# Normalised attention with relative position terms, then a capacity-limited expert layer

A Trainium2 kernel in raw Bass, and a series of changes to it. Each change is traced through the code, then its result is given.

The first part loops over two images and four heads, and treats each head's 4096 query tokens in eight blocks of 512. The tensor engine forms score tiles in four `SP` banks, row-maximum halves (at the start of a head also in `SP`) and height terms in two `MX` banks, and value sums in `PV`. The scalar engine takes exponentials, the vector engine reduces maxima and forms low fp16 parts, and GpSimd shares the low parts and copies the height windows. The second part, `experts`, gathers each expert's tokens, splits the weights into 16 high and low pieces, runs two matrix layers and scatters the rows to the output. Counted semaphores order all of it; many start from an offset such as `START` or `NBUF`, so that first waits on empty buffers pass.

## The inputs

The reference program's inputs, by name, type and shape:

~~~text
x: float32 [2, 256, 64, 64]
L0_conv_qkv_w: float32 [768, 256]
L0_conv_height_rel: float32 [127, 64]
L0_conv_width_rel: float32 [127, 64]
L0_ffn_gate_w: float32 [256, 8]
L0_ffn_gate_b: float32 [8]
L0_ffn_w1: float32 [8, 256, 1024]
L0_ffn_b1: float32 [8, 1024]
L0_ffn_w2: float32 [8, 1024, 256]
L0_ffn_b2: float32 [8, 256]
~~~

## The kernel

This version passes the check below. Parts that the changes do not touch are left out, as marked.

~~~python
import concourse.bass as bass
from concourse import mybir
from contextlib import ExitStack
F32 = mybir.dt.float32
F16 = mybir.dt.float16
I32 = mybir.dt.int32
U32 = mybir.dt.uint32
ALU = mybir.AluOpType
ACT = mybir.ActivationFunctionType
AX = mybir.AxisListType
P = 128
BATCH, C, SIDE = 2, 256, 64
TOK = SIDE * SIDE
HEADS, DH = 4, 64
KC = C // P
NT = TOK // P
QB = 512
NB = TOK // QB
SUB = QB // P
ROWS = QB // SIDE
UNITS = TOK // (2 * P)
NBUF = 4
VW = 2 * DH + 1
WIN = 2 * SIDE - 1
WINP = SIDE - 1 + P
EXPERTS, FF, CAP = 8, 1024, 1280
TT = BATCH * NT
ST = CAP // P
SLOTS = EXPERTS * CAP
KF = FF // P
NONE = 1 << 20
CHUNKS = [(0, 4), (4, 3), (7, 3)]
S16 = 16.0
QK = S16 * DH ** -0.5
SHIFT = 7.0
POOL_UNITS = UNITS // 4
VEC_UNITS = UNITS - POOL_UNITS
HALVES = 2 * UNITS
AHEAD = 8
U_CHAIN = 12
def halves_in(u, more, more2):
    if u < U_CHAIN:
        return [(1, AHEAD + 2 * u + i) for i in range(2)] if more else []
    return [(2, k) for k in {12: (), 13: (0, 1), 14: (2, 3, 4), 15: (5, 6, 7)}[u]] if more2 else []
def by_pool(u):
    return u % 4 == 3
def vec_index(u):
    return u - (u + 1) // 4
assert VEC_UNITS % 2 == 0
assert AHEAD + 2 * U_CHAIN == HALVES and UNITS == 16
SG = 8
NSG = NT // SG
NG4 = 4
START = 1
def wait_apart(eng, sem, count, passed):
    eng.wait_ge(sem, count)
    eng.sem_inc(passed, 1)
def attention_and_norm(nc, ctx, xt, whead, wv, hrt, wrt, onehots, ident_h, utri, iota_e, gate_w, gate_b, t_dram, xn_dram,
                       slot_tab, out):
    def sb(name, shape, dt):
        return ctx.enter_context(nc.sbuf_tensor(name, shape, dt))
    def sem(name):
        return ctx.enter_context(nc.semaphore(name))
    XN = sb("XN", [P, KC, TOK], F32)
    T = sb("T", [P, NT, C], F32)
    V = sb("V", [P, HEADS, NT, VW + 1], F16)
    VS = sb("VS", [P, NT, VW + 1], F16)
    QA = sb("QA", [P, TOK], F16)
    QBf = sb("QBf", [P, TOK], F16)
    QC = [sb(f"QC{i}", [P, TOK], F16) for i in range(2)]
    KA = sb("KA", [P, TOK], F16)
    KB = sb("KB", [P, TOK], F16)
    KCC = sb("KCC", [P, TOK], F16)
    PH = sb("PH", [P, NBUF, 2, QB], F16)
    PL = sb("PL", [P, NBUF, 2, QB], F16)
    PF = sb("PF", [P, 2, 2, QB], F32)
    PFP = sb("PFP", [P, 2, QB], F32)
    WH = sb("WH", [P, KC, 2 * DH], F32)
    WV = sb("WV", [P, KC, HEADS * DH], F32)
    RELH = sb("RELH", [DH, 2, WINP], F16)
    RELL = sb("RELL", [DH, 2, WINP], F16)
    G = sb("G", [P, SUB, SIDE], F32)
    G2 = sb("G2", [P, SUB, SIDE], F32)
    MROW = sb("MROW", [P, SUB], F32)
    MNEG = sb("MNEG", [P, SUB], F32)
    DIAG = sb("DIAG", [P, SUB, P], F16)
    IDH = sb("IDH", [P, P], F16)
    IDF = sb("IDF", [P, P], F32)
    ONEH = sb("ONEH", [P, P], F16)
    WB = sb("WB", [DH, 2, 2 * P], F16)
    QS = sb("QS", [DH, 2, QB], F16)
    PVS = sb("PVS", [P, SUB, VW], F32)
    PVR = sb("PVR", [P, SUB], F32)
    PVO = G2
    EPS6 = sb("EPS6", [P, 1], F32)
    EPS5 = sb("EPS5", [P, 1], F32)
    MV = sb("MV", [P, NT, 2], F32)
    RSTD = sb("RSTD", [P, NT], F32)
    RSTD2 = sb("RSTD2", [P, NT], F32)
    PLF = PL[:].rearrange("p a b n -> p (a b n)").bitcast(F32)
    XNT = QBf[:].bitcast(F32).rearrange("p (a c) -> p a c", a=2 * NG4)
    REL = PLF[0:DH, 0:2 * WINP].rearrange("p (a w) -> p a w", a=2)
    XTT = PLF[:, 2 * C:6 * C].rearrange("p (a c) -> p a c", a=4)
    STAT = PLF[:, 6 * C:6 * C + 6 * NT].rearrange("p (t s) -> p t s", s=6)
    GW = sb("GW", [P, KC, EXPERTS], F32)
    SP = ctx.enter_context(nc.psum_tensor("SP", [P, 4, 512], F32))
    MX = ctx.enter_context(nc.psum_tensor("MX", [P, 2, 512], F32))
    PV = ctx.enter_context(nc.psum_tensor("PV", [P, 2, 512], F32))
    def value_bank(i):
        return MX[:, i % 2, :] if i % 4 < 2 else PV[:, i % 2, :]
    def pair_banks(k):
        i = (k // 2) % 3
        return SP[:, 2 * i:2 * i + 2, :] if i < 2 else MX[:]
    def ahead_banks(k):
        i = (k // 2) % 2
        return SP[:, 2 * i:2 * i + 2, :]
    UT = sb("UT", [P, P], F32)
    ONE = sb("ONE", [P, P], F32)
    GB = sb("GB", [P, EXPERTS], F32)
    IE = sb("IE", [P, EXPERTS], F32)
    IDS = sb("IDS", [P, TT], I32)
    LG = sb("LG", [P, NT, EXPERTS], F32)
    CNT = sb("CNT", [P, EXPERTS], F32)
    ONES_T = sb("ONES_T", [P, NT], F32)
    SCAT = sb("SCAT", [P, NT], I32)
    IDW = sb("IDW", [P, NT, 2], I32)
    EMPTY = PH[:].rearrange("p a b n -> p (a b n)").bitcast(I32)[:, 0:2 * SLOTS // P]
    PFF = PF[:].rearrange("p a b n -> p (a b n)")
    EX, CA, OH, TOTS, POS = (PFF[:, i * NT * EXPERTS:(i + 1) * NT * EXPERTS].rearrange("p (t e) -> p t e", e=EXPERTS)
                             for i in range(5))
    CUM = PFF[:, 5 * NT * EXPERTS:6 * NT * EXPERTS].rearrange("p (e t) -> p e t", e=EXPERTS)
    RTAB = sb("RTAB", [P, 10, NT], F32)
    RNAMES = ("max", "sum", "prob", "code", "pos", "kept", "rel", "rel2", "slot", "w")
    def R_(name):
        return RTAB[:, RNAMES.index(name), :]
# ... lines 136 to 192 left out
    NCONST = 11
    with nc.Block() as block:
        @block.sync
        def _(sp):
            sp.dma_start(REL[:, 0, 0:WIN], hrt).then_inc(s_const, 16)
            sp.dma_start(REL[:, 1, 0:WIN], wrt).then_inc(s_const, 16)
            sp.dma_start(WV[:], wv.rearrange("(k p) n -> p k n", p=P)).then_inc(s_const, 16)
            sp.dma_start(KA[DH:P, :], onehots[0]).then_inc(s_const, 16)
            sp.dma_start(KB[DH:P, :], onehots[0]).then_inc(s_const, 16)
            sp.dma_start(KCC[DH:P, :], onehots[1]).then_inc(s_const, 16)
            sp.dma_start(IDF[:], ident_h).then_inc(s_const, 16)
            sp.dma_start(GW[:], gate_w.rearrange("(k p) e -> p k e", p=P)).then_inc(s_const, 16)
            sp.dma_start(UT[:], utri).then_inc(s_const, 16)
            sp.dma_start(GB[:], gate_b.partition_broadcast(P)).then_inc(s_const, 16)
            sp.dma_start(IE[:], iota_e).then_inc(s_const, 16)
            sp.wait_ge(s_ones, 1)
            sp.dma_start(slot_tab.rearrange("(p t) w -> p (t w)", p=P), EMPTY).then_inc(s_zero, 16)
            with sp.Fori(0, BATCH) as b:
                wait_apart(sp, s_td, START + b * 32, s_passed)
                sp.wait_ge(s_lge, START + b)
                sp.dma_start(T[:], xt[bass.ds(b, 1)].rearrange("o (t p) c -> p (o t) c", p=P)).then_inc(s_t, 16)
                with sp.Fori(0, HEADS) as h:
                    sp.wait_ge(s_qkl, START + (b * HEADS + h) * NB)
                    sp.dma_start(WH[:], whead[bass.ds(h, 1)].rearrange("o (k p) n -> p (o k) n", p=P)).then_inc(s_wh, 16)
                sp.wait_ge(s_out, START + (b + 1) * (HEADS * NB))
                sp.dma_start(t_dram[bass.ds(b * NT, NT)].rearrange("t p c -> p t c"), T[:]).then_inc(s_td, 16)
                sp.dma_start(out[bass.ds(b * NT, NT)].rearrange("t p c -> p t c"), T[:]).then_inc(s_td, 16)
                for g in range(NT // NG4):
                    sp.wait_ge(s_tn, (b * 2 + 1) * NT + (g + 1) * NG4)
                    half = XNT[:, (g % 2) * NG4:(g % 2 + 1) * NG4, :]
                    sp.dma_start(xn_dram[bass.ds(b * NT + g * NG4, NG4)].rearrange("t p c -> p t c"), half)\
                      .then_inc(s_xd[g % 2], 16)
            sp.wait_ge(s_td, START + BATCH * 32)
            sp.wait_ge(s_zero, 16)
            for i in range(2):
                sp.wait_ge(s_xd[i], START + BATCH * (NT // NG4 // 2) * 16)
        @block.gpsimd
        def _(pool):
            nc.gpsimd.memset(ONEH[:], 1.0)
            nc.gpsimd.memset(REL[:, :, WIN:WINP], 0.0)
            nc.gpsimd.memset(EPS6[:], 1e-6)
            nc.gpsimd.memset(EPS5[:], 1e-5)
            nc.gpsimd.memset(V[:, :, :, DH:DH + 1], S16)
            nc.gpsimd.memset(ONE[:], 1.0)
            nc.gpsimd.memset(ONES_T[:], 1.0)
            nc.gpsimd.memset(CNT[:], 0.0)
            slots = EMPTY.rearrange("p (t w) -> p t w", w=2)
            nc.gpsimd.memset(slots[:, :, 1], 0)
            nc.gpsimd.memset(slots[:, :, 0], NONE).then_inc(s_ones, 1)
            nc.gpsimd.iota(IDS[:], [[P, TT]], channel_multiplier=1).then_inc(s_ids, 1)
            pool.wait_ge(s_zero, 16)
            with pool.Fori(0, BATCH) as b:
                def windows(h, n, j):
                    pool.wait_ge(s_rel, 3)
                    pool.wait_ge(s_dup, b * HEADS + h + 1)
                    wait_apart(pool, s_r, START + n, s_passed)
                    win = bass.ds(j * (-ROWS) + (SIDE - ROWS), 2 * SIDE)
                    nc.gpsimd.tensor_copy(WB[:, 0, 0:2 * SIDE], RELH[:, 0, win])
                    nc.gpsimd.tensor_copy(WB[:, 1, 0:2 * SIDE], RELL[:, 0, win])
                    nc.gpsimd.tensor_copy(QS[:, 0, :], QA[0:DH, bass.ds(j * QB, QB)])
                    nc.gpsimd.tensor_copy(QS[:, 1, :], QC[0][0:DH, bass.ds(j * QB, QB)]).then_inc(s_win, 1)
                def low_units(n, lo, hi):
                    for i in range(lo, hi):
                        wait_apart(pool, s_e, n * UNITS + 4 * i + 4 + NBUF, s_passed)
                        nc.gpsimd.tensor_tensor(PL[:, 3, :, :], PFP[:], PH[:, 3, :, :], ALU.subtract).then_inc(s_plp, 1)
                with pool.Fori(0, HEADS) as h:
                    n0 = (b * HEADS + h) * NB
                    windows(h, n0, 0)
                    with pool.Fori(0, NB - 1) as j:
                        low_units(n0 + j, 0, 2)
                        windows(h, n0 + j + 1, j + 1)
                        low_units(n0 + j, 2, POOL_UNITS)
                    low_units(n0 + NB - 1, 0, POOL_UNITS)
                wait_apart(pool, s_slots, START + b + 1, s_passed)
                for t in range(NT):
                    nc.gpsimd.indirect_dma_start(slot_tab, bass.IndirectOffsetOnAxis(ap=SCAT[:, t:t + 1], axis=0),
                                                 IDW[:, t, :], None, bounds_check=SLOTS - 1, oob_is_err=False)\
                      .then_inc(s_sc, 16)
                pool.wait_ge(s_sc, (b + 1) * (NT * 16))
                pool.sem_inc(s_scd, 1)
            pool.wait_ge(s_sc, TT * 16)
        @block.tensor
        def _(pe):
            mm = nc.tensor.matmul
            def cols(j, size=QB):
                return bass.ds(j * size, size)
            def scores(n, j, jq, u, buf_unit, halves=((), ())):
                bank = 2 * (buf_unit % 2)
                pe.wait_ge(s_e, n * UNITS + buf_unit + NBUF - 1)
                for i in range(2):
                    t = 2 * u + i
                    for d, k in halves[i]:
                        max_half(n + d, j + d, k)
                    out = SP[:, bank + i, :]
                    mm(out, KA[:, t * P:(t + 1) * P], QA[:, cols(jq)], start=True, stop=False)
                    mm(out, KB[:, t * P:(t + 1) * P], QBf[:, cols(jq)], start=False, stop=False)
                    last = mm(out, KCC[:, t * P:(t + 1) * P], QC[t // (NT // 2)][:, cols(jq)], start=False, stop=True)
                last.then_inc(s_s, 1)
            def add_values(n, u):
                if by_pool(u):
                    pe.wait_ge(s_plp, START + n * POOL_UNITS + u // 4 + 1)
                else:
                    pe.wait_ge(s_pl, n * VEC_UNITS + vec_index(u) + 1 + NBUF)
                if u == 0:
                    pe.wait_ge(s_pvs, START + n)
                for ns in range(SUB):
                    out = PV[:, ns // 2, (ns % 2) * VW:(ns % 2 + 1) * VW]
                    for i in range(2):
                        t = 2 * u + i
                        first = t == 0 and ns % 2 == 0
                        mm(out, PH[:, u % NBUF, i, ns * P:(ns + 1) * P], VS[:, t, 0:VW], start=first,
                           stop=False, skip_group_check=True)
                        last = mm(out[:, 0:DH + 1], PL[:, u % NBUF, i, ns * P:(ns + 1) * P], VS[:, t, 0:DH + 1], start=False,
                                  stop=(t == NT - 1), skip_group_check=True)
                last.then_inc(s_pv, 1)
            def max_half(n, j, k):
                pe.wait_ge(s_mxr, n * HALVES + k + 1)
                if k == 0:
                    pe.wait_ge(s_rhl, START + n)
                mm(MX[:, k % 2, :], QA[:, bass.ds(j * QB + (k // 8) * P, P)], KA[:, (k % 8) * QB:(k % 8 + 1) * QB],
                   start=True, stop=True).then_inc(s_mx, 1)
            def height_by_token(n):
                pe.wait_ge(s_mxr, (n + 1) * HALVES + 2)
                pe.wait_ge(s_win, n + 1)
                for ns in range(SUB):
                    win = ROWS - 2 - 2 * ns
                    last = mm(MX[:, 0, ns * (SIDE + 1):(ns + 1) * (SIDE + 1)], QS[:, 0, ns * P:(ns + 1) * P],
                              WB[:, 0, win:win + SIDE + 1], start=(ns == 0), stop=(ns == SUB - 1), skip_group_check=True)
                last.then_inc(s_rh, 1)
            def height_minus_max(n):
                pe.wait_ge(s_diag, START + n + 1)
                for ns in range(SUB):
                    mm(MX[:, 1, ns * P:(ns + 1) * P], ONEH[:], DIAG[:, ns, :], start=(ns == 0), stop=False,
                       skip_group_check=True)
                for r in range(ROWS):
                    hi, lo = (WB[:, i, ROWS - 1 - r:ROWS - 1 - r + SIDE] for i in range(2))
                    qh, ql = (QS[:, i, r * SIDE:(r + 1) * SIDE] for i in range(2))
                    out = MX[0:DH, 1, r * SIDE:(r + 1) * SIDE]
                    mm(out, hi, qh, start=False, stop=False, skip_group_check=True)
                    mm(out, lo, qh, start=False, stop=False, skip_group_check=True)
                    last = mm(out, hi, ql, start=False, stop=True, skip_group_check=True)
                last.then_inc(s_r, 1)
# ... lines 335 to 341 left out
            with pe.Fori(0, BATCH) as b:
# ... lines 343 to 364 left out
                with pe.Fori(0, HEADS) as h:
                    hh = b * HEADS + h
                    pe.wait_ge(s_wh, (hh + 1) * 16)
                    wait_apart(pe, s_e, hh * (NB * UNITS) + NBUF, s_passed)
                    for c in range(NB):
                        pe.wait_ge(s_qkl, START + hh * NB + max(c - 3, 0))
# ... lines 371 to 387 left out
                    n0 = hh * NB
                    pe.wait_ge(s_rhl, START + n0)
                    def max_pair(jj, k, banks):
                        for i in range(2):
                            last = mm(banks[:, i, :], QA[:, jj * QB + (k // 8) * P:jj * QB + (k // 8 + 1) * P],
                                      KA[:, (k % 8 + i) * QB:(k % 8 + i + 1) * QB], start=True, stop=True)
                        last.then_inc(s_mx, 2)
                    for k in range(0, HALVES, 2):
                        if k >= 6:
                            pe.wait_ge(s_mxr, n0 * HALVES + 2 + k - 4)
                        max_pair(0, k, pair_banks(k))
                    height_by_token(n0)
                    for k in range(0, AHEAD, 2):
                        if k == AHEAD - 2:
                            height_minus_max(n0)
                        if k >= 4:
                            pe.wait_ge(s_mxr, (n0 + 1) * HALVES + 2 + k - 2)
                        max_pair(1, k, ahead_banks(k))
                    pe.wait_ge(s_dup, hh + 1)
                    pe.wait_ge(s_rhl, START + n0 + 1)
                    scores(n0, 0, 0, 0, 0)
                    pe.wait_ge(s_mxr, (n0 + 1) * HALVES + 2 + AHEAD)
                    scores(n0, 0, 0, 1, 1)
                    def block_of(n, j, more, more2):
                        for u in range(UNITS):
                            now = halves_in(u, more, more2)
                            inner = ([], []) if u == U_CHAIN + 1 else (now[0:1], now[1:2])
                            if u == U_CHAIN and more:
                                height_by_token(n + 1)
                            if u < UNITS - 2:
                                scores(n, j, j, u + 2, u + 2, inner)
                            elif more:
                                if u == UNITS - 2:
                                    pe.wait_ge(s_rhl, START + n + 2)
                                scores(n, j, j + 1, u + 2 - UNITS, u + 2, inner)
                            for d, k in now[len(inner[0] + inner[1]):]:
                                max_half(n + d, j + d, k)
                            if u == U_CHAIN and more:
                                height_minus_max(n + 1)
                            add_values(n, u)
                    with pe.Fori(0, NB - 2) as j:
                        block_of(n0 + j, j, True, True)
                    block_of(n0 + NB - 2, NB - 2, True, False)
                    block_of(n0 + NB - 1, NB - 1, False, False)
                def logits(t):
# ... lines 433 to 445 left out
                mm(SP[:, 0, 0:NT * EXPERTS], UT[:], oh, start=True, stop=True)
                mm(SP[:, 1, 0:NT * EXPERTS], ONE[:], oh, start=True, stop=True).then_inc(s_cnt, 1)
        @block.scalar
        def _(act):
            A = nc.scalar.activation
            def exp_unit(n, buf_unit):
                w = n * UNITS + buf_unit
                act.wait_ge(s_s, w + 1)
                act.wait_ge(s_pv, w + 1)
                if by_pool(buf_unit):
                    wait_apart(act, s_plp, START + n * POOL_UNITS + buf_unit // 4, s_passed)
                    pf = PFP[:]
                else:
                    act.wait_ge(s_pl, n * VEC_UNITS + vec_index(buf_unit) + NBUF - 1)
                    pf = PF[:, vec_index(buf_unit) % 2, :, :]
                src = SP[:, 2 * (buf_unit % 2):2 * (buf_unit % 2) + 2, :]
                A(PH[:, buf_unit % NBUF, :, :], src, ACT.Exp, scale=1.0 / (S16 * S16))
                A(pf, src, ACT.Exp, scale=1.0 / (S16 * S16)).then_inc(s_e, 1)
            def height_high(n, j):
                wait_apart(act, s_r, START + n + 1, s_passed)
                for i in range(2):
                    last = A(QC[i][DH:DH + 32, bass.ds(j * QB, QB)], MX[32 * i:32 * i + 32, 1, :], ACT.Copy)
                last.then_inc(s_rhh, 1)
            def diagonal(n):
                act.wait_ge(s_rel, 3)
                act.wait_ge(s_r, START + n)
                wait_apart(act, s_mneg, n + 1, s_passed)
                for ns in range(SUB):
                    last = A(DIAG[:, ns, :], IDH[:], ACT.Copy, scale=MNEG[:, ns:ns + 1])
                last.then_inc(s_diag, 1)
# ... lines 476 to 480 left out
            with act.Fori(0, BATCH) as b:
# ... lines 482 to 493 left out
                for t in range(NT):
                    if t % SG == 0 and 0 < t < NT - SG:
                        root(0, t // SG + 1)
                    act.wait_ge(s_tx, b * (2 * NT) + t + 1)
                    A(XN[:, :, t * P:(t + 1) * P], SP[:, t % 4, 0:C].rearrange("p (k n) -> p k n", k=KC), ACT.Copy).then_inc(s_te, 1)
                    if t % 2 and t >= 5:
                        value_high((t - 5) // 2)
                value_high(NT // 2 - 2)
                value_high(NT // 2 - 1)
                with act.Fori(0, HEADS) as h:
                    hh = b * HEADS + h
                    for c in range(NB):
                        col = slice(c * QB, (c + 1) * QB)
                        act.wait_ge(s_qk, hh * NB + c + 1)
                        A(QA[0:DH, col], SP[0:DH, c % 4, :], ACT.Copy, scale=S16)
                        A(KA[0:DH, col], SP[DH:P, c % 4, :], ACT.Copy, scale=QK).then_inc(s_qkh, 1)
                    for g in range(NB):
                        act.wait_ge(s_rw, hh * NB + g + 1)
                        A(QA[DH:P, :].rearrange("p (h w) -> p w h", w=SIDE)[:, g * ROWS:(g + 1) * ROWS, :],
                          SP[0:DH, g % 4, :].rearrange("p (w h) -> p w h", w=ROWS), ACT.Copy).then_inc(s_rwh, 1)
                    n0 = hh * NB
                    A(VS[:, :, 0:VW], V[:, bass.ds(h, 1), :, 0:VW].rearrange("p o t v -> p (o t) v"), ACT.Copy)
# ... lines 516 to 519 left out
                    wait_apart(act, s_qkl, START + (hh + 1) * NB, s_passed)
                    A(QC[1][0:DH, :], QC[0][0:DH, :], ACT.Copy).then_inc(s_dup, 1)
                    diagonal(n0)
                    height_high(n0, 0)
                    exp_unit(n0, 0)
                    exp_unit(n0, 1)
                    def block_of(n, j, more):
                        for u in range(UNITS):
                            if u == U_CHAIN and more:
                                diagonal(n + 1)
                            if u < UNITS - 2 or more:
                                exp_unit(n, u + 2)
                            if u == U_CHAIN and more:
                                height_high(n + 1, j + 1)
                        act.wait_ge(s_pv, (n + 1) * UNITS + NBUF)
                        act.wait_ge(s_out, START + n)
                        for i in range(2):
                            last = A(PVS[:, 2 * i:2 * i + 2, :], PV[:, i, 0:2 * VW].rearrange("p (s v) -> p s v", s=2), ACT.Copy)
                        last.then_inc(s_pvs, 1)
                    with act.Fori(0, NB - 1) as j:
# ... lines 540 to 543 left out
                for t in range(NT):
# ... lines 545 to 547 left out
                    act.wait_ge(s_lg, START + b * NT + max(t - 3, 0))
                    A(XTT[:, t % 4, :], SP[:, t % 4, 0:C], ACT.Copy).then_inc(s_te, 1)
                act.wait_ge(s_sh, b + 1)
                A(EX[:], LG[:], ACT.Exp).then_inc(s_ex, 1)
        @block.vector
        def _(dve):
            def low_unit(n, buf_unit):
                if by_pool(buf_unit):
                    return
                dve.wait_ge(s_e, n * UNITS + buf_unit + 1 + NBUF)
                nc.vector.tensor_tensor(PL[:, buf_unit % NBUF, :, :], PF[:, vec_index(buf_unit) % 2, :, :], PH[:, buf_unit % NBUF, :, :],
                                        ALU.subtract).then_inc(s_pl, 1)
            def reduce_half(n, k):
                dve.wait_ge(s_mx, n * HALVES + k + 1)
                nc.vector.tensor_reduce(G[:, k // 8, (k % 8) * 8:(k % 8 + 1) * 8],
                                        MX[:, k % 2, :].rearrange("p (h w) -> p h w", w=SIDE), AX.X, ALU.max).then_inc(s_mxr, 1)
            def row_maximum(n):
                dve.wait_ge(s_rh, n + 1)
                rh = MX[:, 0, 0:SUB * (SIDE + 1)].rearrange("p (s w) -> p s w", s=SUB)
                dve.wait_ge(s_mxr, (n + 1) * HALVES + 2)
                nc.vector.scalar_tensor_tensor(G2[0:64], rh[0:64, :, 1:SIDE + 1], S16, G[0:64], ALU.mult, ALU.add)
                nc.vector.scalar_tensor_tensor(G2[64:P], rh[64:P, :, 0:SIDE], S16, G[64:P], ALU.mult, ALU.add).then_inc(s_g2, 1)
                dve.wait_ge(s_g2, n + 1)
                nc.vector.tensor_reduce(MROW[:], G2[:], AX.X, ALU.max).then_inc(s_mrow, 1)
                dve.wait_ge(s_mrow, n + 1)
                dve.wait_ge(s_diag, START + n)
                nc.vector.tensor_scalar(MNEG[:], MROW[:], -1.0 / S16, S16 * SHIFT, ALU.mult, ALU.add).then_inc(s_mneg, 1)
            def height_low(n, j):
                col = bass.ds(j * QB, QB)
                dve.wait_ge(s_rhh, n + 1)
                for i in range(2):
                    last = nc.vector.tensor_tensor(QC[i][DH + 32:P, col], MX[32 * i:32 * i + 32, 1, :], QC[i][DH:DH + 32, col],
                                                   ALU.subtract)
                last.then_inc(s_rhl, 1)
            dve.wait_ge(s_rel, 1)
            nc.vector.tensor_tensor(RELL[:], REL[:], RELH[:], ALU.subtract).then_inc(s_rel, 1)
            with dve.Fori(0, BATCH) as b:
# ... lines 585 to 616 left out
                def value_low_after(t):
                    if t % 2 and t >= 7:
                        value_low((t - 7) // 2)
# ... lines 620 to 625 left out
                with dve.Fori(0, HEADS) as h:
# ... lines 627 to 635 left out
                        def wide(t):
                            return t[DH:P, :].rearrange("p (h w) -> p w h", w=SIDE)[:, g * ROWS:(g + 1) * ROWS, :]
# ... lines 638 to 641 left out
                    def reduce_pair(n, k, banks):
                        dve.wait_ge(s_mx, n * HALVES + k + 2)
                        nc.vector.tensor_reduce(G[:, k // 8, (k % 8) * 8:(k % 8 + 2) * 8],
                                                banks.rearrange("p a (h w) -> p (a h) w", w=SIDE), AX.X, ALU.max).then_inc(s_mxr, 2)
                    for k in range(0, HALVES, 2):
                        reduce_pair(n0, k, pair_banks(k))
                    row_maximum(n0)
                    for k in range(0, AHEAD, 2):
                        if k == AHEAD - 2:
                            height_low(n0, 0)
                        reduce_pair(n0 + 1, k, ahead_banks(k))
                    low_unit(n0, 0)
                    def attention_out(n, j):
                        dve.wait_ge(s_pvs, START + n + 1)
                        nc.vector.reciprocal(PVR[:], PVS[:, :, DH]).then_inc(s_pvr, 1)
                        nc.vector.tensor_tensor(PVO[:], PVS[:, :, 0:DH], PVS[:, :, DH + 1:VW], ALU.add).then_inc(s_pvo, 1)
                        dve.wait_ge(s_pvr, n + 1)
                        dve.wait_ge(s_pvo, n + 1)
                        for ns in range(SUB):
                            res = T[:, bass.ds(j * SUB + ns, 1), bass.ds(h * DH, DH)].rearrange("p o d -> p (o d)")
                            last = nc.vector.scalar_tensor_tensor(res, PVO[:, ns, :], PVR[:, ns:ns + 1], res, ALU.mult, ALU.add)
                        last.then_inc(s_out, 1)
                    def block_of(n, j, more, more2, out):
                        for u in range(UNITS):
                            now = halves_in(u, more, more2)
                            early = 0 if u == U_CHAIN + 1 else 2
                            for d, k in now[:early]:
                                reduce_half(n + d, k)
                            if u == U_CHAIN and more:
                                row_maximum(n + 1)
                            if u < UNITS - 1 or more:
                                low_unit(n, u + 1)
                            for d, k in now[early:]:
                                reduce_half(n + d, k)
                            if u == U_CHAIN and more:
                                height_low(n + 1, j + 1)
                            if u == 2 and out:
                                attention_out(n - 1, j - 1)
                    block_of(n0, 0, True, True, False)
                    with dve.Fori(1, NB - 2) as j:
                        block_of(n0 + j, j, True, True, True)
# ... lines 683 to 690 left out
                NSTEPS = 18
# ... lines 692 to 695 left out
                def wide(a):
                    return a.unsqueeze(2).broadcast_to([P, NT, EXPERTS])
                def per_tile(a):
                    return a.unsqueeze(1).broadcast_to([P, NT, EXPERTS])
                V_ = nc.vector
# ... lines 701 to 733 left out
def build(nc, xt, whead, wv, hrt, wrt, onehots, ident, utri, iota_e, gate_w, gate_b, w1, b1, w2, b2, out):
    t_dram = nc.dram_tensor("t_dram", [TT, P, C], F32, kind="Internal").ap()
    xn_dram = nc.dram_tensor("xn_dram", [TT, P, C], F32, kind="Internal").ap()
    slot_tab = nc.dram_tensor("slot_tab", [SLOTS, 2], I32, kind="Internal").ap()
# ... lines 738 to 742 left out
def experts(nc, ctx, ident, w1, b1, w2, b2, xn_dram, t_dram, slot_tab, out):
    XS, WS, HS = 16.0, 256.0, 16.0
    NY = 5
    NPC = 8
    PIECE = KC * FF // NPC
    FMAX = 3.4028234663852886e38
    NCH = len(CHUNKS)
    HU = NCH * KF
    SPLIT_AT = {(3 * q) // 2: q for q in range(2 * NPC)}
    TURN_AT = {0: 0, 2: 1, 4: 2, 6: 3, 8: 4, 16: 5, 18: 6, 20: 7, 22: 8}
    LAST_TURN = ST - 1
    POOL_PIECES = (1, 4, 7, 10, 13)
    VEC_PIECES = tuple(q for q in range(2 * NPC) if q not in POOL_PIECES)
    NVP, NPP = len(VEC_PIECES), len(POOL_PIECES)
    VEC_W1, POOL_W1 = (len([q for q in pieces if q < NPC]) for pieces in (VEC_PIECES, POOL_PIECES))
    assert len(TURN_AT) == ST - 1 and max(SPLIT_AT) < HU
    def sb(name, shape, dt):
        return ctx.enter_context(nc.sbuf_tensor(name, shape, dt))
    def sem(name):
        return ctx.enter_context(nc.semaphore(name))
    ID = sb("ID", [P, P], F32)
    SLOT = sb("SLOT", [P, SLOTS // P, 2], I32)
    FROM = sb("FROM", [P, SLOTS // P], I32)
    XC = sb("XC", [P, 2, ST], I32)
    TC = sb("TC", [P, ST], I32)
    OC = sb("OC", [P, ST], I32)
    XG = sb("XG", [P, ST, C], F32)
    TG = sb("TG", [P, ST, C], F32)
    XTH = sb("XTH", [P, 2, KC, CAP], F16)
    XTL = sb("XTL", [P, 2, KC, CAP], F16)
# ... lines 773 to 779 left out
    HH = sb("HH", [P, NCH, KF, 512], F16)
    HL = sb("HL", [P, NCH, KF, 512], F16)
    HF = sb("HF", [P, 2, 512], F32)
    YT = sb("YT", [P, C], F32)
    YP_ = sb("YP_", [P, C], F32)
    YN_ = sb("YN_", [P, C], F32)
    MP = sb("MP", [P, C], I32)
    MN = sb("MN", [P, C], I32)
    LIM = sb("LIM", [P, 2, C], F32)
    YS = sb("YS", [P, NY, C], F32)
    OS = sb("OS", [P, NY, C], F32)
    PS = ctx.enter_context(nc.psum_tensor("PS", [P, 8, 512], F32))
    TRP, HP, YP = PS[:, 0:2, :], PS[:, 2:5, :], PS[:, 5:8, :]
# ... lines 793 to 822 left out
    with nc.Block() as block:
# ... lines 824 to 829 left out
        def piece(par, q):
            src, dst = (W1F, W1P[par]) if q < NPC else (W2F, W2P[par])
            sl = slice((q % NPC) * PIECE, (q % NPC + 1) * PIECE)
            return src[:, sl], dst[:, 1, sl], dst[:, 0, sl]
        @block.sync
        def _(sp):
            sp.sem_inc(s_wl, START)
            sp.sem_inc(s_wlp, START)
            sp.dma_start(SLOT[:], slot_tab.rearrange("(t p) w -> p t w", p=P)).then_inc(s_idx, 16)
            def load_w1(m):
                sp.dma_start(W1F[:].rearrange("p (k f) -> p k f", k=KC),
                             w1[bass.ds(m, 1)].rearrange("o (k p) f -> p (o k) f", p=P)).then_inc(s_w1, 16)
            def load_w2(m):
                sp.dma_start(W2F[:].rearrange("p (k c) -> p k c", k=KF),
                             w2[bass.ds(m, 1)].rearrange("o (k p) c -> p (o k) c", p=P)).then_inc(s_w2, 16)
            load_w1(0)
            load_w2(0)
            sp.dma_start(ID[:], ident).then_inc(s_b, 16)
            sp.dma_start(B1F[:], b1).then_inc(s_b, 16)
            sp.dma_start(B2[:], b2.rearrange("e c -> (e c)").partition_broadcast(P).rearrange("p (e c) -> p e c", c=C))\
              .then_inc(s_b, 16)
            def load_next(m):
                wait_apart(sp, s_wl, START + m * NVP + VEC_W1, s_passed)
                wait_apart(sp, s_wlp, START + m * NPP + POOL_W1, s_passed)
                load_w1(m + 1)
                wait_apart(sp, s_wl, START + (m + 1) * NVP, s_passed)
                wait_apart(sp, s_wlp, START + (m + 1) * NPP, s_passed)
                load_w2(m + 1)
            with sp.Fori(0, EXPERTS - 1) as m:
                load_next(m)
        @block.gpsimd
        def _(pool):
# ... lines 862 to 864 left out
            def split_low(m, par, q):
                wait_apart(pool, s_wh, m * (2 * NPC) + q + 1, s_passed)
                src, lo, hi = piece(par, q)
                nc.gpsimd.tensor_scalar(src, src, WS, None, ALU.mult).then_inc(s_ws, 1)
                wait_apart(pool, s_ws, m * NPP + POOL_PIECES.index(q) + 1, s_passed)
                nc.gpsimd.tensor_tensor(lo, src, hi, ALU.subtract).then_inc(s_wlp, 1)
            def take_index(m, par):
                nc.gpsimd.tensor_copy(XC[:, par, :], FROM[:, bass.ds(m * ST, ST)]).then_inc(s_xc, 1)
                wait_apart(pool, s_xc, m + 1, s_passed)
            def gather(m, par, s):
                wait_apart(pool, s_xt, m * ST + s + 1, s_passed)
                nc.gpsimd.indirect_dma_start(XG[:, s, :], None, xn, bass.IndirectOffsetOnAxis(ap=XC[:, par, s:s + 1], axis=0),
                                             bounds_check=TT * P - 1, oob_is_err=False).then_inc(s_xg[s], 16)
            def residual(s):
                nc.gpsimd.indirect_dma_start(TG[:, s, :], None, tt, bass.IndirectOffsetOnAxis(ap=TC[:, s:s + 1], axis=0),
                                             bounds_check=TT * P - 1, oob_is_err=False).then_inc(s_tg[s], 16)
            def finish(m, s):
                wait_apart(pool, s_tg[s], (m + 1) * 16, s_passed)
                if s >= NY:
                    wait_apart(pool, s_od[s % NY], m * (ST // NY * 16) + 16, s_passed)
                wait_apart(pool, s_ye, START + m * ST + s + 1, s_passed)
                nc.gpsimd.tensor_tensor(OS[:, s % NY, :], YS[:, s % NY, :], TG[:, s, :], ALU.add).then_inc(s_add, 1)
                wait_apart(pool, s_add, m * ST + s + 1 + NY, s_passed)
                nc.gpsimd.indirect_dma_start(rows_out, bass.IndirectOffsetOnAxis(ap=OC[:, s:s + 1], axis=0), OS[:, s % NY, :],
                                             None, bounds_check=TT * P - 1, oob_is_err=False).then_inc(s_od[s % NY], 16)
            nc.gpsimd.memset(LIM[:, 0], 10000.0)
            nc.gpsimd.memset(LIM[:, 1], -10000.0).then_inc(s_lim, 1)
            pool.wait_ge(s_from, 1)
            take_index(0, 0)
            for s in range(ST):
# ... lines 895 to 898 left out
            for s in range(ST):
                gather(1, 1, s)
            def body(m, par, more, more2):
                def split(q):
                    if more:
                        split_low(m + 1, 1 - par, q)
# ... lines 905 to 908 left out
                nc.gpsimd.tensor_copy(TC[:], FROM[:, bass.ds(m * ST, ST)])
                nc.gpsimd.tensor_copy(OC[:], SLOT[:, bass.ds(m * ST, ST), 0]).then_inc(s_oc, 1)
                if more2:
                    wait_apart(pool, s_xt, (m + 1) * ST + ST, s_passed)
                    take_index(m + 2, par)
                wait_apart(pool, s_oc, m + 1, s_passed)
                for s in range(ST // 2):
                    residual(s)
# ... lines 917 to 932 left out
                for i in range(NY):
                    wait_apart(pool, s_od[i], (m + 1) * (ST // NY * 16), s_passed)
            each_expert(pool, body)
        @block.tensor
        def _(pe):
            mm = nc.tensor.matmul
            pe.sem_inc(s_xt, ST)
            pe.sem_inc(s_y, ST)
            pe.sem_inc(s_hh, 3)
            pe.sem_inc(s_add, NY)
            for s in (s_xl, s_ye, s_hl):
                pe.sem_inc(s, START)
            pe.wait_ge(s_b, 48)
            def turn(mt, s):
                pe.wait_ge(s_xg[s], (mt + 1) * 16)
                pe.wait_ge(s_xl, START + mt * ST + max(s - 1, 0))
                for k in range(KC):
                    last = nc.tensor.transpose(TRP[:, s % 2, k * P:(k + 1) * P], XG[:, s, k * P:(k + 1) * P], ID[:])
                last.then_inc(s_xt, 1)
            def body(m, par, more, more2):
                pe.wait_ge(s_wl, START + (m + 1) * NVP)
                pe.wait_ge(s_wlp, START + (m + 1) * NPP)
                pe.wait_ge(s_xl, START + (m + 1) * ST)
                w1p = W1P[par][:].rearrange("p a (k f) -> p a k f", k=KC)
                w2p = W2P[par][:].rearrange("p a (k c) -> p a k c", k=KF)
# ... lines 958 to 972 left out
                def rows(c):
                    t0, nt = CHUNKS[c]
                    pe.wait_ge(s_hl, START + m * HU + (c + 1) * KF)
                    for t in range(nt):
                        s = t0 + t
# ... lines 978 to 997 left out
        def _(act):
            A = nc.scalar.activation
            def split_high(m, par, q):
                act.wait_ge(s_w1 if q < NPC else s_w2, (m + 1) * 16)
                act.wait_ge(s_y, m * ST)
                src, _, hi = piece(par, q)
                A(hi, src, ACT.Copy, scale=WS).then_inc(s_wh, 1)
            def turned(mt, par, s):
                act.wait_ge(s_xt, mt * ST + s + 1 + ST)
                A(XTH[:, par, :, s * P:(s + 1) * P], TRP[:, s % 2, 0:C].rearrange("p (k n) -> p k n", k=KC), ACT.Copy,
                  scale=XS).then_inc(s_xh, 1)
            def body(m, par, more, more2):
                for c in range(NCH):
                    t0, nt = CHUNKS[c]
                    act.wait_ge(s_y, m * ST + t0 + nt)
                    for f in range(KF):
                        g = c * KF + f
                        wait_apart(act, s_h, m * HU + g + 1, s_passed)
                        src = HP[:, g % 3, 0:nt * P]
                        bias = B1[:, bass.ds(m, 1), f]
                        A(HH[:, c, f, 0:nt * P], src, ACT.Relu, bias=bias, scale=HS / (XS * WS))
                        wait_apart(act, s_hl, START + m * HU + max(g - 1, 0), s_passed)
                        A(HF[:, g % 2, 0:nt * P], src, ACT.Relu, bias=bias, scale=HS / (XS * WS)).then_inc(s_hh, 1)
                        if more and g in SPLIT_AT:
                            split_high(m + 1, 1 - par, SPLIT_AT[g])
                        if more and g in TURN_AT:
                            turned(m + 1, 1 - par, TURN_AT[g])
                if more:
                    turned(m + 1, 1 - par, LAST_TURN)
            act.wait_ge(s_b, 48)
            A(B1[:], B1F[:], ACT.Copy, scale=HS).then_inc(s_b1, 1)
            act.wait_ge(s_b1, 1)
            for q in range(2 * NPC):
                split_high(0, 0, q)
            for s in range(ST):
                turned(0, 0, s)
            each_expert(act, body)
        @block.vector
        def _(dve):
            V_ = nc.vector
# ... lines 1038 to 1043 left out
            def turned(mt, par, s):
                dve.wait_ge(s_xh, mt * ST + s + 1)
                V_.scalar_tensor_tensor(XTL[:, par, :, s * P:(s + 1) * P], TRP[:, s % 2, 0:C].rearrange("p (k n) -> p k n", k=KC),
                                        XS, XTH[:, par, :, s * P:(s + 1) * P], ALU.mult, ALU.subtract).then_inc(s_xl, 1)
# ... lines 1048 to 1097 left out
def kernel(**inputs):
# ... lines 1099 to 1108 left out
    arrays = {
# ... lines 1110 to 1117 left out
        "iota_e": np.tile(np.arange(EXPERTS, 0, -1, dtype=np.float32), (P, 1)),
# ... lines 1119 to 1126 left out
    for name, a in arrays.items():
        a = np.ascontiguousarray(a)
        feeds["in_" + name] = a
        args.append(nc.dram_tensor("in_" + name, a.shape, mybir.dt.from_np(a.dtype), kind="ExternalInput").ap())
    out = nc.dram_tensor("out_dram", (TT, P, C), F32, kind="ExternalOutput").ap()
# ... lines 1132 to 1136 left out
~~~

## The check

Each version is built for the chip and then run in the instruction-level simulator with its race detector on. The run must end, and the outputs must be finite and agree with the reference within bounds. A version can fail by a data race (a PSUM bank conflict among them), a semaphore race, a deadlock, NaN or inf, wrong values, a read of memory that it has not written, or a refusal by the build. The simulator fills memory that was never written with NaN and refuses most reads of bytes that still belong to an earlier tile.

## Change 1, to the kernel above

This one passes the check and is taken as given; some later changes start from it.

~~~diff
--- before.py
+++ after.py
@@ -276,8 +276,19 @@
             mm = nc.tensor.matmul
             def cols(j, size=QB):
                 return bass.ds(j * size, size)
-            def scores(n, j, jq, u, buf_unit, halves=((), ())):
+            def scores(n, j, jq, u, buf_unit, halves=((), ()), height=None):
                 bank = 2 * (buf_unit % 2)
+                if height:
+                    pe.wait_ge(s_e, n * UNITS + buf_unit + NBUF - 1)
+                    for t in (0, 1):
+                        out = SP[:, bank + t, :]
+                        mm(out, KA[:, t * P:(t + 1) * P], QA[:, cols(jq)], start=True, stop=False)
+                        mm(out, KB[:, t * P:(t + 1) * P], QBf[:, cols(jq)], start=False, stop=False)
+                    height()
+                    for t in (0, 1):
+                        last = mm(SP[:, bank + t, :], KCC[:, t * P:(t + 1) * P], QC[0][:, cols(jq)], start=False, stop=True)
+                    last.then_inc(s_s, 1)
+                    return
                 pe.wait_ge(s_e, n * UNITS + buf_unit + NBUF - 1)
                 for i in range(2):
                     t = 2 * u + i
~~~

## Change 2, on top of change 1

~~~diff
--- before.py
+++ after.py
@@ -36,18 +36,19 @@
 POOL_UNITS = UNITS // 4
 VEC_UNITS = UNITS - POOL_UNITS
 HALVES = 2 * UNITS
-AHEAD = 8
+AHEAD = 6
 U_CHAIN = 12
 def halves_in(u, more, more2):
     if u < U_CHAIN:
-        return [(1, AHEAD + 2 * u + i) for i in range(2)] if more else []
-    return [(2, k) for k in {12: (), 13: (0, 1), 14: (2, 3, 4), 15: (5, 6, 7)}[u]] if more2 else []
+        first = AHEAD + 2 * u + (u > 6) + (u > 10)
+        return [(1, first + i) for i in range(3 if u in (6, 10) else 2)] if more else []
+    return [(2, k) for k in {12: (), 13: (), 14: (0, 1, 2, 3), 15: (4, 5)}[u]] if more2 else []
 def by_pool(u):
     return u % 4 == 3
 def vec_index(u):
     return u - (u + 1) // 4
 assert VEC_UNITS % 2 == 0
-assert AHEAD + 2 * U_CHAIN == HALVES and UNITS == 16
+assert AHEAD + 2 * U_CHAIN + 2 == HALVES and UNITS == 16
 SG = 8
 NSG = NT // SG
 NG4 = 4
@@ -216,12 +217,12 @@
                     sp.dma_start(WH[:], whead[bass.ds(h, 1)].rearrange("o (k p) n -> p (o k) n", p=P)).then_inc(s_wh, 16)
                 sp.wait_ge(s_out, START + (b + 1) * (HEADS * NB))
                 sp.dma_start(t_dram[bass.ds(b * NT, NT)].rearrange("t p c -> p t c"), T[:]).then_inc(s_td, 16)
-                sp.dma_start(out[bass.ds(b * NT, NT)].rearrange("t p c -> p t c"), T[:]).then_inc(s_td, 16)
                 for g in range(NT // NG4):
                     sp.wait_ge(s_tn, (b * 2 + 1) * NT + (g + 1) * NG4)
                     half = XNT[:, (g % 2) * NG4:(g % 2 + 1) * NG4, :]
                     sp.dma_start(xn_dram[bass.ds(b * NT + g * NG4, NG4)].rearrange("t p c -> p t c"), half)\
                       .then_inc(s_xd[g % 2], 16)
+                sp.dma_start(out[bass.ds(b * NT, NT)].rearrange("t p c -> p t c"), T[:]).then_inc(s_td, 16)
             sp.wait_ge(s_td, START + BATCH * 32)
             sp.wait_ge(s_zero, 16)
             for i in range(2):
@@ -428,12 +429,14 @@
                             if u < UNITS - 2:
                                 scores(n, j, j, u + 2, u + 2, inner)
                             elif more:
-                                if u == UNITS - 2:
+                                def next_height():
                                     pe.wait_ge(s_rhl, START + n + 2)
-                                scores(n, j, j + 1, u + 2 - UNITS, u + 2, inner)
+                                scores(n, j, j + 1, u + 2 - UNITS, u + 2, inner, next_height if u == UNITS - 2 else None)
                             for d, k in now[len(inner[0] + inner[1]):]:
                                 max_half(n + d, j + d, k)
                             if u == U_CHAIN and more:
+                                height_by_token(n + 1)
+                            if u == U_CHAIN + 1 and more:
                                 height_minus_max(n + 1)
                             add_values(n, u)
                     with pe.Fori(0, NB - 2) as j:
@@ -536,11 +539,11 @@
                     exp_unit(n0, 1)
                     def block_of(n, j, more):
                         for u in range(UNITS):
-                            if u == U_CHAIN and more:
-                                diagonal(n + 1)
                             if u < UNITS - 2 or more:
                                 exp_unit(n, u + 2)
                             if u == U_CHAIN and more:
+                                diagonal(n + 1)
+                            if u == U_CHAIN + 1 and more:
                                 height_high(n + 1, j + 1)
                         act.wait_ge(s_pv, (n + 1) * UNITS + NBUF)
                         act.wait_ge(s_out, START + n)
@@ -657,10 +660,11 @@
                     for k in range(0, HALVES, 2):
                         reduce_pair(n0, k, pair_banks(k))
                     row_maximum(n0)
-                    for k in range(0, AHEAD, 2):
-                        if k == AHEAD - 2:
-                            height_low(n0, 0)
+                    for k in range(0, 4, 2):
                         reduce_pair(n0 + 1, k, ahead_banks(k))
+                    height_low(n0, 0)
+                    for k in range(4, AHEAD):
+                        reduce_half(n0 + 1, k)
                     low_unit(n0, 0)
                     def attention_out(n, j):
                         dve.wait_ge(s_pvs, START + n + 1)
@@ -675,7 +679,7 @@
                     def block_of(n, j, more, more2, out):
                         for u in range(UNITS):
                             now = halves_in(u, more, more2)
-                            early = 0 if u == U_CHAIN + 1 else 2
+                            early = 0 if u == U_CHAIN + 2 else 2
                             for d, k in now[:early]:
                                 reduce_half(n + d, k)
                             if u == U_CHAIN and more:
@@ -684,7 +688,7 @@
                                 low_unit(n, u + 1)
                             for d, k in now[early:]:
                                 reduce_half(n + d, k)
-                            if u == U_CHAIN and more:
+                            if u == U_CHAIN + 1 and more:
                                 height_low(n + 1, j + 1)
                             if u == 2 and out:
                                 attention_out(n - 1, j - 1)
~~~

The change lowers `AHEAD` to 6, redistributes the halves, shifts the height steps in `block_of`, uses `height` in `scores`, and moves the `out` store. Two things are to be checked: whether the tensor engine computes each listed half once, into the bank that `reduce_half` or `reduce_pair` reads, and whether `height_by_token` writes `MX` and raises `s_rh` once per block, as `row_maximum` counts.

`halves_in` lists halves 6 to 31 of block n + 1 over u = 0 to 11, and 0 to 5 of block n + 2 at u = 14 and 15. At u = 14 `inner` holds halves 0 and 1, but the `height` branch of `scores` returns without using `halves`, and the loop behind it starts at `now[2:]`. Those two halves are dropped. In the head, `max_pair(1, 4, ahead_banks(4))` writes `SP[:, 0:2, :]` while `reduce_half(n0 + 1, 4)` reads `MX`. This place fails, though the head only yields wrong maxima and the drop waits for u = 14.

At u = 12 of the first block `height_by_token(n + 1)` stands twice, before `scores` and after the halves. The head's call leaves `s_rh` at 1; these make it 2 and 3. `row_maximum(1)` waits for 2, so the first call releases its read of `MX[:, 0, :]`. The second call's `s_mxr` and `s_win` targets are already met, and it writes the same 260 columns. The Trainium skill's page "PSUM — Partial Sum Buffer" calls two engines in one bank and quadrant at once a collision. It comes two units before the drop.

Verdict: it fails with a data race.

Result: the version failed with a data race.

~~~text
PsumBankConflict: PSUM bank conflict (core 0): DVE READ(MX) and the earlier PE WRITE(MX) both use PSUM bank 4, partitions 0-31, and nothing orders them: the earlier instruction is PE instruction #722 and engine DVE is only synchronized with PE instructions through #712. Two engines may not access one 2048-byte PSUM bank within the same 32-partition quadrant at the same time, reads included and whether or not their bytes overlap (here partitions 0-127 on PE and 0-63 on DVE): the bank is one single-ported RAM per partition and the hardware does not arbitrate. On trn2 the NEFF runs to completion and NRT reports TRAINIUM_NC_ERROR_TYPE_PSUM_COLLISION (NRT_EXEC_COMPLETED_WITH_ERR, code 1004), a colliding read can return corrupted data and a colliding Activation or DVE write is mostly dropped; measured for every pairing of a PE write, an Activation read or write and a DVE read or write in one block, clean across quadrants and across banks. Order the two with a semaphore wait, or put them on different banks. (neuron-cc's scheduler fences such pairs, in a pass concourse does not run; Tile serializes the accesses to each PSUM bank.)
[cut]
~~~

## Change 3, to the kernel above

~~~diff
--- before.py
+++ after.py
@@ -879,9 +879,9 @@
                 nc.gpsimd.indirect_dma_start(TG[:, s, :], None, tt, bass.IndirectOffsetOnAxis(ap=TC[:, s:s + 1], axis=0),
                                              bounds_check=TT * P - 1, oob_is_err=False).then_inc(s_tg[s], 16)
             def finish(m, s):
-                wait_apart(pool, s_tg[s], (m + 1) * 16, s_passed)
+                pool.wait_ge(s_tg[s], (m + 1) * 16)
                 if s >= NY:
-                    wait_apart(pool, s_od[s % NY], m * (ST // NY * 16) + 16, s_passed)
+                    pool.wait_ge(s_od[s % NY], m * (ST // NY * 16) + 16)
                 wait_apart(pool, s_ye, START + m * ST + s + 1, s_passed)
                 nc.gpsimd.tensor_tensor(OS[:, s % NY, :], YS[:, s % NY, :], TG[:, s, :], ALU.add).then_inc(s_add, 1)
                 wait_apart(pool, s_add, m * ST + s + 1 + NY, s_passed)
~~~

The change replaces two `wait_apart` calls in `finish` with plain waits that no longer increment `s_passed`. Two things are to be checked: whether the plain waits on `s_tg[s]` and `s_od[s % NY]`, with the `s_ye` wait behind them, can be built and hold the add that reads `TG` and writes `OS`, and whether no wait depends on the removed `s_passed` increments.

`wait_apart` is `eng.wait_ge(sem, count)` followed by `eng.sem_inc(passed, 1)`; the change keeps the first statement with the same targets. Two plain waits ahead of a `wait_apart` already build on this queue: `windows` has `s_rel`, `s_dup`, then `s_r`. The add stands behind all three waits, of which the `s_od` one is there for s >= 5 only. `residual(s)` adds 16 to `s_tg[s]` per expert, so `(m + 1) * 16` is its full count, which the Trainium skill's page "DMA: Bandwidth & Descriptors" gives as the sign that all data landed. Each `s_od` slot gets `ST // NY` = 2 scatters, 32 per expert. For s >= 5 the target m * 32 + 16 covers the scatter of tile s - 5, which read the same `OS` slot. For s < 5 the unchanged `s_od[i]` waits at the end of the previous expert's `body` cover the slot. `TG` is loaded and `OS` is free when the add starts.

The dropped statements raise `s_passed`, which `wait_apart` takes as `passed` and increments without testing. The waits that follow test `s_ye` and `s_add`. `s_add` starts at `NY` = 5 through `pe.sem_inc(s_add, NY)` and gains one per add, so m * 10 + s + 6 is exactly this add's count. Ten tiles remove fifteen increments of `s_passed`, and no printed wait tests `s_passed`.

Verdict: it passes the check.

Result: the version passed the check.

## Change 4, to the kernel above

~~~diff
--- before.py
+++ after.py
@@ -833,8 +833,6 @@
             return src[:, sl], dst[:, 1, sl], dst[:, 0, sl]
         @block.sync
         def _(sp):
-            sp.sem_inc(s_wl, START)
-            sp.sem_inc(s_wlp, START)
             sp.dma_start(SLOT[:], slot_tab.rearrange("(t p) w -> p t w", p=P)).then_inc(s_idx, 16)
             def load_w1(m):
                 sp.dma_start(W1F[:].rearrange("p (k f) -> p k f", k=KC),
@@ -940,7 +938,7 @@
             pe.sem_inc(s_y, ST)
             pe.sem_inc(s_hh, 3)
             pe.sem_inc(s_add, NY)
-            for s in (s_xl, s_ye, s_hl):
+            for s in (s_wl, s_wlp, s_xl, s_ye, s_hl):
                 pe.sem_inc(s, START)
             pe.wait_ge(s_b, 48)
             def turn(mt, s):
~~~

The change moves the `START` increments of `s_wl` and `s_wlp` from the sync engine to the tensor engine. Two things are to be checked: whether each of the two semaphores receives `START` exactly once, ahead of any wait that could keep the tensor engine from issuing it, and whether `load_next`'s waits still imply that the pieces of `W1F` and `W2F` have been read.

The tensor engine's `for` loop names `s_wl` and `s_wlp` once each, so each receives `START`, which is 1, once. The only instructions ahead of that loop are four other `pe.sem_inc` calls, and the first wait, `pe.wait_ge(s_b, 48)`, comes after it. This place holds.

`load_next(0)` waits on `s_wl` for `START + m * NVP + VEC_W1`, 1 + 0 + 5 = 6: `START` and vector pieces 0, 2, 3, 5 and 6. `START` now comes from a queue that runs unsynchronized with both the sync and the vector engine. The sixth vector piece is 8, the first of `W2F`. `load_w2(0)` is issued before this wait, and the scalar engine splits all 16 pieces of expert 0 on `s_w1` and `s_w2`, its `s_y` target being 0. Piece 8 therefore does not depend on the sync engine's wait.

The count 6 can be made by `START` and five pieces, or by six pieces with `START` late, so the wait is not tied to one set of increments. A chip would not be harmed: either set holds the first five vector pieces, so that engine's reads of `W1F` are over.

Verdict: it fails with a semaphore race.

Result: the version failed with a semaphore race.

~~~text
SemaphoreRace: DVE (I-10337) increments semaphore 167:e_w_low from 6 to 7 and is not ordered after SP (I-5926)'s wait for it >= 6, which can be met by PE (I-7125) (incremented it to 1) and also by this update: on hardware the wait may pass after either.
~~~

## Change 5, on top of change 1

~~~diff
--- before.py
+++ after.py
@@ -36,18 +36,19 @@
 POOL_UNITS = UNITS // 4
 VEC_UNITS = UNITS - POOL_UNITS
 HALVES = 2 * UNITS
-AHEAD = 8
+AHEAD = 6
 U_CHAIN = 12
 def halves_in(u, more, more2):
     if u < U_CHAIN:
-        return [(1, AHEAD + 2 * u + i) for i in range(2)] if more else []
-    return [(2, k) for k in {12: (), 13: (0, 1), 14: (2, 3, 4), 15: (5, 6, 7)}[u]] if more2 else []
+        first = AHEAD + 2 * u + (u > 6) + (u > 10)
+        return [(1, first + i) for i in range(3 if u in (6, 10) else 2)] if more else []
+    return [(2, k) for k in {12: (), 13: (), 14: (0, 1, 2, 3), 15: (4, 5)}[u]] if more2 else []
 def by_pool(u):
     return u % 4 == 3
 def vec_index(u):
     return u - (u + 1) // 4
 assert VEC_UNITS % 2 == 0
-assert AHEAD + 2 * U_CHAIN == HALVES and UNITS == 16
+assert AHEAD + 2 * U_CHAIN + 2 == HALVES and UNITS == 16
 SG = 8
 NSG = NT // SG
 NG4 = 4
@@ -216,12 +217,12 @@
                     sp.dma_start(WH[:], whead[bass.ds(h, 1)].rearrange("o (k p) n -> p (o k) n", p=P)).then_inc(s_wh, 16)
                 sp.wait_ge(s_out, START + (b + 1) * (HEADS * NB))
                 sp.dma_start(t_dram[bass.ds(b * NT, NT)].rearrange("t p c -> p t c"), T[:]).then_inc(s_td, 16)
-                sp.dma_start(out[bass.ds(b * NT, NT)].rearrange("t p c -> p t c"), T[:]).then_inc(s_td, 16)
                 for g in range(NT // NG4):
                     sp.wait_ge(s_tn, (b * 2 + 1) * NT + (g + 1) * NG4)
                     half = XNT[:, (g % 2) * NG4:(g % 2 + 1) * NG4, :]
                     sp.dma_start(xn_dram[bass.ds(b * NT + g * NG4, NG4)].rearrange("t p c -> p t c"), half)\
                       .then_inc(s_xd[g % 2], 16)
+                sp.dma_start(out[bass.ds(b * NT, NT)].rearrange("t p c -> p t c"), T[:]).then_inc(s_td, 16)
             sp.wait_ge(s_td, START + BATCH * 32)
             sp.wait_ge(s_zero, 16)
             for i in range(2):
@@ -408,32 +409,33 @@
                             pe.wait_ge(s_mxr, n0 * HALVES + 2 + k - 4)
                         max_pair(0, k, pair_banks(k))
                     height_by_token(n0)
-                    for k in range(0, AHEAD, 2):
-                        if k == AHEAD - 2:
-                            height_minus_max(n0)
-                        if k >= 4:
-                            pe.wait_ge(s_mxr, (n0 + 1) * HALVES + 2 + k - 2)
+                    for k in range(0, 4, 2):
                         max_pair(1, k, ahead_banks(k))
+                    height_minus_max(n0)
+                    pe.wait_ge(s_mxr, (n0 + 1) * HALVES + 2 + 2)
+                    def first_height():
+                        pe.wait_ge(s_rhl, START + n0 + 1)
                     pe.wait_ge(s_dup, hh + 1)
-                    pe.wait_ge(s_rhl, START + n0 + 1)
-                    scores(n0, 0, 0, 0, 0)
-                    pe.wait_ge(s_mxr, (n0 + 1) * HALVES + 2 + AHEAD)
+                    scores(n0, 0, 0, 0, 0, height=first_height)
+                    pe.wait_ge(s_mxr, (n0 + 1) * HALVES + 2 + 4)
+                    for k in range(4, AHEAD):
+                        max_half(n0 + 1, 1, k)
                     scores(n0, 0, 0, 1, 1)
                     def block_of(n, j, more, more2):
                         for u in range(UNITS):
                             now = halves_in(u, more, more2)
-                            inner = ([], []) if u == U_CHAIN + 1 else (now[0:1], now[1:2])
-                            if u == U_CHAIN and more:
-                                height_by_token(n + 1)
+                            inner = ([], []) if u == U_CHAIN + 2 else (now[0:1], now[1:2])
                             if u < UNITS - 2:
                                 scores(n, j, j, u + 2, u + 2, inner)
                             elif more:
-                                if u == UNITS - 2:
+                                def next_height():
                                     pe.wait_ge(s_rhl, START + n + 2)
-                                scores(n, j, j + 1, u + 2 - UNITS, u + 2, inner)
+                                scores(n, j, j + 1, u + 2 - UNITS, u + 2, inner, next_height if u == UNITS - 2 else None)
                             for d, k in now[len(inner[0] + inner[1]):]:
                                 max_half(n + d, j + d, k)
                             if u == U_CHAIN and more:
+                                height_by_token(n + 1)
+                            if u == U_CHAIN + 1 and more:
                                 height_minus_max(n + 1)
                             add_values(n, u)
                     with pe.Fori(0, NB - 2) as j:
@@ -536,11 +538,11 @@
                     exp_unit(n0, 1)
                     def block_of(n, j, more):
                         for u in range(UNITS):
-                            if u == U_CHAIN and more:
-                                diagonal(n + 1)
                             if u < UNITS - 2 or more:
                                 exp_unit(n, u + 2)
                             if u == U_CHAIN and more:
+                                diagonal(n + 1)
+                            if u == U_CHAIN + 1 and more:
                                 height_high(n + 1, j + 1)
                         act.wait_ge(s_pv, (n + 1) * UNITS + NBUF)
                         act.wait_ge(s_out, START + n)
@@ -657,10 +659,11 @@
                     for k in range(0, HALVES, 2):
                         reduce_pair(n0, k, pair_banks(k))
                     row_maximum(n0)
-                    for k in range(0, AHEAD, 2):
-                        if k == AHEAD - 2:
-                            height_low(n0, 0)
+                    for k in range(0, 4, 2):
                         reduce_pair(n0 + 1, k, ahead_banks(k))
+                    height_low(n0, 0)
+                    for k in range(4, AHEAD):
+                        reduce_half(n0 + 1, k)
                     low_unit(n0, 0)
                     def attention_out(n, j):
                         dve.wait_ge(s_pvs, START + n + 1)
~~~

The change lowers `AHEAD` to 6, reworks the head's opening, shifts tensor and scalar height steps in `block_of`, and moves the `out` store. Two things are to be checked: whether the vector engine's `height_low` at `U_CHAIN` waits on no `height_high` that itself needs later vector work, and whether the opening reuses `SP` and `MX` banks only after `s_mxr` and `s_rhl` show them read.

At u = 12 the vector engine runs `row_maximum(n + 1)`, `low_unit(n, 13)`, then `height_low(n + 1, j + 1)`, which waits for `height_high(n + 1, j + 1)` at scalar u = 13. Before that the scalar engine runs `exp_unit(n, 14)`, `diagonal(n + 1)` and `exp_unit(n, 15)`. The first needs the low part of unit 12, made at vector u = 11; the second needs `s_mneg` from `row_maximum`; the third needs the pool's unit 11. On the tensor engine `add_values(n, 12)` needs low part 12 and `scores(n, 15)` needs exponential 13, and `height_minus_max(n + 1)` follows. Every vector result used precedes `height_low`, so no circle forms.

In the opening `height_by_token(n0)` waits for all 32 reductions, so pairs 0 and 2 enter free `SP` banks. Unit 0 takes `SP[:, 0:2, :]` once `s_mxr` shows pair 0 reduced, and unit 1 takes the other two after pair 2. Halves 4 and 5 enter `MX` after `first_height` passes `s_rhl`. `height_low(n0, 0)` raises it after reading `MX[:, 1, :]`, and behind `row_maximum`, whose `s_g2` wait shows `MX[:, 0, :]` read. Each reuse follows its last read.

Verdict: it passes the check.

Result: the version passed the check.

## Change 6, on top of change 5

~~~diff
--- before.py
+++ after.py
@@ -538,6 +538,8 @@
                     exp_unit(n0, 1)
                     def block_of(n, j, more):
                         for u in range(UNITS):
+                            if u == U_CHAIN and more:
+                                diagonal(n + 1)
                             if u < UNITS - 2 or more:
                                 exp_unit(n, u + 2)
                             if u == U_CHAIN and more:
@@ -678,7 +680,7 @@
                     def block_of(n, j, more, more2, out):
                         for u in range(UNITS):
                             now = halves_in(u, more, more2)
-                            early = 0 if u == U_CHAIN + 1 else 2
+                            early = 0 if u == U_CHAIN + 2 else 2
                             for d, k in now[:early]:
                                 reduce_half(n + d, k)
                             if u == U_CHAIN and more:
@@ -687,7 +689,7 @@
                                 low_unit(n, u + 1)
                             for d, k in now[early:]:
                                 reduce_half(n + d, k)
-                            if u == U_CHAIN and more:
+                            if u == U_CHAIN + 1 and more:
                                 height_low(n + 1, j + 1)
                             if u == 2 and out:
                                 attention_out(n - 1, j - 1)
~~~

The change adds a `diagonal(n + 1)` call before `exp_unit` at `U_CHAIN` and moves the vector engine's deferred reductions and `height_low` one unit later. Two things are to be checked: whether `DIAG` is written and `s_diag` raised once per block, as `height_minus_max` and `row_maximum` count, and whether the later `height_low` raises `s_rhl` without needing tensor work that waits on it.

At `u == U_CHAIN` the scalar engine now runs `diagonal(n + 1)`, `exp_unit(n, 14)` and `diagonal(n + 1)` again. Each call writes the four `DIAG[:, ns, :]` and raises `s_diag`. The second call tests the same targets as the first: `s_rel` 3, `s_r` START + n + 1 and `s_mneg` n + 2, all met before the first call wrote. The `exp_unit` between them waits for `scores(n, 14)`, low part 12 and value sums up to unit 10, which rest on exponentials up to unit 12, earlier than the first call. No wait shows the first write of `DIAG[:, 0, :]` complete when the second is issued, in the first block already. The count is wrong too: `s_diag` reaches START + 3 after block 0, so `height_minus_max(2)` is released before `diagonal(2)`, one block later.

`height_low` at vector u = 13 needs `height_high` at scalar u = 13, which needs `height_minus_max` at tensor u = 13. The tensor waits on `s_rhl`, in `next_height` and in `max_half` at k == 0, come at u = 14. This place holds; the unordered `DIAG` writes remain.

Verdict: it fails with a data race.

Result: the version failed with a data race.

~~~text
RaceCondition: Single-core race (core 0)
WRITE(DIAG) without proper synchronization with prior op WRITE(DIAG) which is Activation instruction #133, but this WRITE is only synchronized with Activation instructions through #130.
Prior Instruction I-3783 : ACT Activation out=[dt.float16@DIAG_set:[[512, 128], [1, 128]]] in=[dt.float16@IDH_set:[[128, 128], [1, 128]], 0, dt.float32@MNEG_set:[[4, 128], [1, 1]], 0] func=ActivationFunctionType.Copy 
Current Instruction I-3800 : ACT Activation out=[dt.float16@DIAG_set:[[512, 128], [1, 128]]] in=[dt.float16@IDH_set:[[128, 128], [1, 128]], 0, dt.float32@MNEG_set:[[4, 128], [1, 1]], 0] func=ActivationFunctionType.Copy 
~~~
